# A change to a kernel

A Trainium2 kernel in raw Bass. Each change is traced through the code before it is run; then its result is given, and at the end why.

## The inputs

The reference program's inputs, by name, type and shape:

~~~text
x: float32 [1, 2048, 256]
ctx_1024: float32 [1, 1601, 256]
mask_1x1xSxS2_ik0: int32 [1, 1, 2048, 1601]
L0_attn_Wq: float32 [256, 256]
L0_attn_Wk: float32 [256, 256]
L0_attn_Wv: float32 [256, 256]
L0_attn_q_gamma: float32 [16]
L0_attn_q_beta: float32 [16]
L0_attn_k_gamma: float32 [16]
L0_attn_k_beta: float32 [16]
L0_attn_Wo: float32 [256, 256]
L0_attn_bo: float32 [256]
L0_xattn_Wq: float32 [256, 256]
L0_xattn_bq: float32 [256]
L0_xattn_Wk: float32 [256, 256]
L0_xattn_bk: float32 [256]
L0_xattn_Wv: float32 [256, 256]
L0_xattn_bv: float32 [256]
L0_xattn_Wo: float32 [256, 256]
L0_xattn_bo: float32 [256]
L0_ffn_weight: float32 [256, 256]
L0_ffn_bias: float32 [256]
L1_attn_w_attn: float32 [768, 256]
L1_attn_b_attn: float32 [768]
L1_attn_w_proj: float32 [256, 256]
L1_attn_b_proj: float32 [256]
L1_attn_w_fc: float32 [1024, 256]
L1_attn_b_fc: float32 [1024]
L1_attn_w_mlp_proj: float32 [256, 1024]
L1_attn_b_mlp_proj: float32 [256]
L1_xattn_q_w: float32 [256, 256]
L1_xattn_q_b: float32 [256]
L1_xattn_k_w: float32 [256, 256]
L1_xattn_k_b: float32 [256]
L1_xattn_v_w: float32 [256, 256]
L1_xattn_v_b: float32 [256]
L1_xattn_o_w: float32 [256, 256]
L1_xattn_o_b: float32 [256]
L1_ffn_gate_w: float32 [8, 256]
L1_ffn_gate_bias: float32 [8]
L1_ffn_w1: float32 [8, 512, 256]
L1_ffn_w2: float32 [8, 256, 512]
L1_ffn_w3: float32 [8, 512, 256]
L1_ffn_sw1: float32 [512, 256]
L1_ffn_sw2: float32 [256, 512]
L1_ffn_sw3: float32 [512, 256]
~~~

## The kernel

This version passes the check below. Parts that the changes do not touch are left out, as marked.

~~~python
from contextlib import ExitStack, contextmanager
import numpy as np
import concourse.bass as bass
from concourse import mybir
F32 = mybir.dt.float32
BF16 = mybir.dt.bfloat16
F16 = mybir.dt.float16
F32R = mybir.dt.float32r
I32 = mybir.dt.int32
I16 = mybir.dt.int16
FP8 = mybir.dt.float8e4
ALU = mybir.AluOpType
# ... lines 13 to 16 left out
S = 2048
S2 = 1601
D = 256
H = 16
HD = D // H
# ... lines 22 to 25 left out
HALF = S // 2
KQ = HD * 3
# ... lines 28 to 36 left out
MASKED = -float(2 ** 30)
# ... lines 38 to 44 left out
def phase(nc):
# ... lines 46 to 49 left out
    def sem(name):
        assert len(sems) < PHASE_SEMAPHORES
        sems.append(nc.alloc_semaphore(name=f"{name}_{number}", num=first + len(sems)))
        return sems[-1]
# ... lines 54 to 58 left out
    def __init__(self, eng, sem, start=0):
        self.eng, self.sem, self.n = eng, sem, start
# ... lines 61 to 64 left out
def attention_phase(nc, e, keys, causal, masked, loads, query, key, value, ahead, projection, normed, eps, kept=None,
# ... lines 66 to 68 left out
    slots = []
    for kt, (a, n) in enumerate(k_tiles):
        for half in range(2):
            first = max(0, a - half * HALF) if causal else 0
            if first < HALF:
                slots.append((kt, n, half, first, causal and a // HALF == half, half == 1))
    ns = len(slots)
    units = []
    for t in range(NT):
        cut = tiles((t + 1) * P, CH) if causal else tiles(keys, -(-keys // -(-keys // CH)))
        units += [(t, i, a, w, causal and a + w == (t + 1) * P) for i, (a, w) in enumerate(cut)]
    nu = len(units)
    pieces_max = max(u[1] for u in units) + 1
    M_BANKS, S_FIRST, O_BANK, P_SLOTS = 3, 3, 7, 4
# ... lines 83 to 88 left out
    last_wide = max(i for i, job in enumerate(work) if job[-1] == CH)
    front = ([("cut", i) for i in range(last_wide)] + [("value", t) for t in range(led)]
             + [("cut", i) for i in range(last_wide, len(work))] + [("value", t) for t in range(led, nk)])
    place = {item: f for f, item in enumerate(front)}
    width = [HALF - slot[3] for slot in slots]
    lead = (0.46 if masks_ahead else 0.36 if causal else 0.28 if not masked else 0.21) * sum(width)
    turn = max(n for n in range(ns) if sum(width[n + 1:ns - 2]) >= lead)
    ring = list(range(turn + 1, ns)) + list(range(turn + 1))
# ... lines 97 to 100 left out
    before = {n: share[ring[i - 1]] if i else 0 for i, n in enumerate(ring)}
    early_units = share[ns - 1]
    with ExitStack() as held, phase(nc) as sem:
# ... lines 104 to 106 left out
        stacks = [held.enter_context(nc.sbuf_tensor(f"stack{i}_{number}", [P, 2 * S], F16))[:, :] for i in range(3)]
# ... lines 108 to 111 left out
        s_ready, exp_done, pv_done = sem("s_ready"), sem("exp_done"), sem("pv_done")
# ... lines 113 to 125 left out
        rec_in = [sem(f"rec_in{c}") for c in range(NC)]
        biased, o_weights_in, sums_spread, inverted = sem("biased"), sem("o_weights_in"), sem("sums_spread"), sem("inverted")
        last_scaled, summed, measured, rooted = sem("last_scaled"), sem("summed"), sem("measured"), sem("rooted")
        last_in = [sem(f"last_in{i}") for i in range(2)]
        centre, normed_sem, counted, added = (sem(n) for n in ("centre", "normed", "counted", "added"))
        turned_back, fetched, weights_in = sem("turned_back"), sem("fetched"), sem("weights_in")
        ahead_in = sem("ahead_in")
        if masks_ahead:
            mask_chain, mask_in = sem("mask_chain"), [sem(f"mask_in{i}") for i in range(2)]
        if select:
            selected = sem("selected")
        v_weights, v_source, v_bias = value
        O_PS = e.ps[:, O_BANK, :]
        heads_out = [slots_memory[:, c * S:(c + 1) * S] for c in range(NC)]
        at = NC * S
        w_out = slots_memory[:, at:at + NC * D].rearrange("p (k n) -> p k n", k=NC)
        at += NC * D
        sums = [slots_memory[:, at + c * P:at + c * P + P] for c in range(NC)]
        last_row, shift = sums[0], e.shift
        rec = [stacks[1 + c].bitcast(F32) for c in range(NC)]
        rows_of, heads_of = (P, P - HD), (slice(0, 8), slice(8, H - 1))
        residual = e.x_nat if kept is None else kept
        PAIR_BANKS = (1, 2, 3, 4, 5, 6, O_BANK, 0)
        OPENED = 4
        of_O = e.osb[(H - 1) % 2]
        def out_bank(t):
            return e.ps[:, PAIR_BANKS[t // 2], (t % 2) * D:(t % 2) * D + D]
# ... lines 153 to 158 stand in the diff
        def front_bank(item):
            return e.ps[:, S_FIRST + place[item] % FRONT, :]
        def store(eng, i):
            job, dst, o, a, n = work[i]
            eng.wait_ge(high, i + 1)
            eng.wait_ge(low, i + 1)
            eng.dma_start(dst[8 * o:8 * o + 8, :, :, a:a + n].rearrange("h d s t -> (h d) s t"),
                          parts[:, i % SLOTS, :, 0:n]).then_inc(stored[i % SLOTS], 16)
        def stored_until(eng, count):
            for j in range(SLOTS):
                eng.wait_ge(stored[j], 16 * len(range(j, count, SLOTS)))
        def quarter(j, rows=32):
            return slice(32 * j, 32 * j + rows)
        def group_rows(stack, g, row, rows):
            return stack[g * ROWS + row:g * ROWS + row + rows, :]
        def place_last(eng, half, some):
            eng.wait_ge(last_scaled, 2 * half + 2)
            eng.wait_ge(scaled, 2 * NC)
            two = slice(2 * half, 2 * half + 2)
            for j in some:
                eng.dma_start(heads_out[1][7:P:8, :].rearrange("d (b j c) -> d b j c", j=4, c=P)[:, two, j, :],
                              of_O[quarter(j, HD), :].rearrange("d (b c) -> d b c", c=P)[:, two, :]).then_inc(last_in[half], 16)
        with nc.Block() as block:
            @block.sync
            def _(sp):
                def load(h):
                    b = h % 3
# ... lines 186 to 192 stand in the diff
                            sp.dma_start(group_rows(qs[b], g, row, HD), e.qd[h, :, q_part, :]).then_inc(stack_in[b], 16)
                def set_units(b):
                    if keys % P:
                        sp.wait_ge(pads_set, b + 1)
                    for g in range(2):
                        sp.dma_start(group_rows(ks[b], g, KQ, KM - KQ), e.units).then_inc(units_in, 16)
                def place_max(h):
                    b = h % 3
                    sp.wait_ge(max_chain, MAX_STEPS * (h + 1))
                    if h:
                        sp.wait_ge(max_in, 32 * h)
                    sp.dma_start(e.md.rearrange("s t (b c) -> b (s t) c", b=4), e.mturn).then_inc(max_out, 16)
                    sp.wait_ge(max_out, 16 * (h + 1))
                    for g in range(2):
                        sp.dma_start(group_rows(qs[b], g, KQ, KM - KQ), e.md.rearrange("s t c -> s (t c)")).then_inc(max_in, 16)
                def keep_out(h):
                    sp.wait_ge(o_copied, h + 1)
                    src = e.osb[h % 2]
                    sp.dma_start(e.sd[h].rearrange("(b j c) -> j b c", j=4, c=P),
                                 src[HD:P:32, :].rearrange("j (b c) -> j b c", c=P)).then_inc(o_out[h % 2], 16)
                    for j in range(4):
                        sp.dma_start(heads_out[h // 8][h % 8:P:8, :].rearrange("d (b j c) -> d b j c", j=4, c=P)[:, :, j, :],
                                     src[quarter(j, HD), :].rearrange("d (b c) -> d b c", c=P)).then_inc(o_out[h % 2], 16)
                def heads_stored(count):
                    for b in range(2):
                        sp.wait_ge(o_out[b], 80 * len(range(b, count, 2)))
                def load_sums(c):
                    heads_stored(heads_of[c].stop)
                    if c:
                        sp.wait_ge(parts_set, 5)
                    sp.dma_start(sums[c][0:rows_of[c]], e.sd[heads_of[c]].rearrange("h (a n) -> (h a) n", n=P)).then_inc(sums_in, 16)
                def store_inverse(c):
                    sp.wait_ge(rec_made, c + 1)
# ... lines 226 to 232 stand in the diff
                for dst, src in loads:
                    sp.dma_start(dst, src).then_inc(loaded, 16)
                for dst, src in ahead:
                    sp.dma_start(dst, src).then_inc(ahead_in, 16)
                if reach_of is not None:
                    for c in range(NC):
                        sp.dma_start(stacks[1 + c].bitcast(F32)[:, 0:S2], reach_of[c * P:(c + 1) * P, :]).then_inc(reach_in, 16)
                set_units(0)
                for i in range(0, len(work), 2):
                    store(sp, i)
                    if i == n_first + 2:
                        stored_until(sp, n_first)
                        load(0)
                stored_until(sp, len(work))
                if reach_of is not None:
                    sp.wait_ge(reaches, NC)
                for b in (1, 2):
                    set_units(b)
                load(1)
                for c in range(NC):
                    sp.dma_start(w_out[:, c, :], projection[c * P:(c + 1) * P].rearrange("(h d) o -> d h o", d=HD)).then_inc(o_weights_in, 16)
                place_max(0)
                for h in range(H):
                    if h + 2 < H:
                        load(h + 2)
                    if h:
                        keep_out(h - 1)
                    if h == 14:
                        load_inverse(0)
                    if h + 1 < H:
# ... lines 263 to 268 left out
                    elif h == 11:
# ... lines 270 to 273 left out
                for half in range(2):
                    place_last(sp, half, (0, 1))
                if later:
                    sp.wait_ge(later_in, 16 * len(later))
                sp.wait_ge(ahead_in, 16 * len(ahead))
                sp.wait_ge(pv_done, H * nk)
# ... lines 280 to 291 left out
            def _(pool):
# ... lines 293 to 297 left out
                pool.wait_ge(ahead_in, 16 * len(ahead))
                if v_bias:
                    if loads:
                        pool.wait_ge(loaded, 16 * len(loads))
                    shift = e.bv_row.rearrange("p (h d) -> p h d", h=H)
                    for t, (a, n) in enumerate(k_tiles):
# ... lines 304 to 312 left out
                if masks_ahead:
# ... lines 314 to 322 left out
                    stages = [e.mask_stage[:, i * HALF:(i + 1) * HALF] for i in range(2)]
                    read_by = []
                    def fetch(i):
                        name, t, rows, cut = pieces[i]
# ... lines 327 to 329 left out
                        nc.gpsimd.dma_start(stages[i % 2].bitcast(I32)[0:rows, 0:end - start],
                                            e.d[name][t * P:t * P + rows, start:end]).then_inc(mask_in[i % 2], 16)
                    fetch(0)
                    for i, (name, t, rows, cut) in enumerate(pieces):
# ... lines 334 to 336 left out
                        for a, n in cut:
                            stage = stages[i % 2][0:rows, a - cut[0][0]:a - cut[0][0] + n]
                            if name == "mask":
                                chain.link(nc.gpsimd.tensor_scalar(e.mask_add[:, t, a:a + n], stage.bitcast(I32), 0.0, MASKED,
                                                                   ALU.is_equal, ALU.mult))
                            else:
                                chain.link(nc.gpsimd.tensor_scalar(stage, stage.bitcast(I32), 0.0, None, ALU.is_equal))
                                chain.link(nc.gpsimd.tensor_copy(e.mask_one[0:rows, t, a:a + n], stage, saturate=False))
                        read_by.append(chain.n)
                if select:
                    for h in range(H):
                        for n, (kt, rows, half, first, diagonal, last) in enumerate(slots):
                            if diagonal:
                                pool.wait_ge(exp_done, h * ns + n + 1)
                                crossed = e.prob[(h * nk + kt) % P_SLOTS][:, kt * P:(kt + 1) * P]
                                nc.gpsimd.affine_select(crossed, crossed, [[1, P]], ALU.is_ge, 0.0, base=0,
# ... lines 353 to 356 left out
                    pool.wait_ge(weights_in, 16 * 4)
                    scale_weights(nc, e, scale_next)
            @block.scalar
            def _(act):
                def copy_out(h):
                    act.wait_ge(pv_done, (h + 1) * nk)
                    if h >= 2:
                        act.wait_ge(o_out[h % 2], 80 * (h // 2))
                    nc.scalar.activation(e.osb[h % 2], O_PS, ACT.Copy).then_inc(o_copied, 1)
                def cut_high(i):
                    (w, bias, src), dst, o, a, n = work[i]
                    act.wait_ge(front_made, place["cut", i] + 1)
                    if i >= SLOTS:
                        act.wait_ge(stored[i % SLOTS], 16 * (i // SLOTS))
                    nc.scalar.activation(parts[:, i % SLOTS, 0, 0:n], front_bank(("cut", i))[:, 0:n], ACT.Identity,
                                         bias=0.0 if bias is None else bias[:, o:o + 1]).then_inc(high, 1)
                if loads:
                    act.wait_ge(loaded, 16 * len(loads))
                for kind, i in front:
                    if kind == "cut":
                        cut_high(i)
                    else:
                        n = k_tiles[i][1]
                        act.wait_ge(front_made, place[kind, i] + 1)
                        source = front_bank((kind, i))[0:n, 0:D].rearrange("p (h d) -> p h d", h=H)
                        nc.scalar.activation(e.values[0:n, i, :, 0:HD], source, ACT.Copy).then_inc(v_kept, 1)
                for h in range(H):
# ... lines 384 to 390 stand in the diff
                                             S_PS(g)[0:rows, first:HALF], ACT.Exp,
                                             scale=e.exp_scale[0:rows, layer:layer + 1]).then_inc(exp_done, 1)
                        if n == 0 and h:
                            copy_out(h - 1)
                copy_out(H - 1)
                nc.scalar.activation(e.std, e.eps5.broadcast_to([P, NT]), ACT.Sqrt).then_inc(rooted, 1)
                act.wait_ge(rooted, 1)
                for half in range(2):
                    place_last(act, half, (2, 3))
                for g in range(NT // 4):
                    four = slice(4 * g, 4 * g + 4)
                    act.wait_ge(measured, g + 1)
                    nc.scalar.activation(e.std[:, four], e.mv[:, four, 1], ACT.Sqrt, bias=eps).then_inc(rooted, 1)
                    if kept is not None and g < OPENED // 2:
                        for t in range(4 * g, 4 * g + 4, 2):
                            both = e.ps[:, PAIR_BANKS[t // 2], :].rearrange("p (t c) -> p t c", t=2)
                            nc.scalar.activation(kept[:, t:t + 2, :], both, ACT.Copy)
                    act.wait_ge(centre, 2 * g + 2)
                    for t in range(4 * g, 4 * g + (4 if g < 3 else 2)):
                        nc.scalar.activation(normed[:, t, :], total(t), ACT.Identity, scale=e.rstd[:, t:t + 1],
                                             bias=shift[:, t:t + 1]).then_inc(normed_sem, 1)
                    if g:
                        act.wait_ge(turned_back, 2 * g - 1)
                        nc.scalar.activation(e.xT[:, 0, (g - 1) * CH:g * CH], e.ps[:, PAIR_BANKS[2 * g - 2], :], ACT.Copy)
                act.wait_ge(turned_back, 2 * g + 1)
                nc.scalar.activation(e.xT[:, 0, g * CH:(g + 1) * CH], e.ps[:, PAIR_BANKS[2 * g], :], ACT.Copy)
            @block.tensor
            def _(pe):
# ... lines 419 to 422 left out
                def made(kind, i):
# ... lines 424 to 426 left out
                    if w is None:
                        for t in range(n // P):
                            at, place_of = bank[:, t * P:(t + 1) * P], a // P + t
                            rows = slice(place_of * 2 * D + src * D + o * P, place_of * 2 * D + src * D + (o + 1) * P)
                            nc.tensor.matmul(at, e.rot_own[:, rows], e.ident, start=True, stop=False)
# ... lines 432 to 445 left out
                def unit(h, u):
                    t, piece, a, w, diagonal = units[u]
                    g, b = h * nu + u, h % 3
                    if u == 0:
                        pe.wait_ge(stack_in[b], 192 * (h // 3 + 1))
                    if g >= M_BANKS:
                        pe.wait_ge(unit_used, g - M_BANKS + 1)
                    bank, first = e.ps[:, g % M_BANKS, :], g % 2 * ROWS
                    rows = slice(first, first + KQ)
                    for j in range(4):
                        last = nc.tensor.matmul(bank[quarter(j), 0:w], qs[b][rows, t * P + 32 * j:t * P + 32 * j + 32],
                                                ks[b][rows, a:a + w], start=True, stop=True)
                    last.then_inc(unit_ready, 1)
                def scores(h, n):
                    kt, rows, half, first, diagonal, _ = slots[n]
                    diagonal = diagonal and not select
                    g, b = h * ns + n, h % 3
                    if n == 0:
                        pe.wait_ge(max_in, 32 * (h + 1))
                    if g >= 2:
                        pe.wait_ge(exp_done, g - 1)
                    groups = -(-rows // 32)
                    for bank in range(2):
                        lo, hi = max(first, bank * CH), (bank + 1) * CH
                        if lo >= hi:
                            continue
                        crossed = diagonal and lo == first
                        at = bank * ROWS
# ... lines 474 to 489 stand in the diff
                        for j in range(-(-rows // 32)):
                            last = nc.tensor.matmul(S_PS(g)[quarter(j), lo:hi], e.big16[0:rows, quarter(j)],
                                                    e.mask_one[0:rows, kt, half * HALF + lo:half * HALF + hi],
                                                    start=False, stop=True)
                    last.then_inc(s_ready, 1)
                def product(h, n):
                    kt, rows, _, _, _, _ = slots[n]
                    tile = h * nk + kt
                    pe.wait_ge(exp_done, h * ns + n + 1)
                    if select:
                        pe.wait_ge(selected, tile + 1)
                    if kt == 0 and h:
                        pe.wait_ge(o_copied, h)
                    if tile == 0 and v_bias:
                        pe.wait_ge(v_shifted, nk)
                    weights = e.prob[tile % P_SLOTS].rearrange("p (b j q) -> p b j q", j=4, q=P)
                    for j in range(4):
                        b0 = max(0, -(-(kt - j) // 4)) if causal else 0
                        if b0 == 4:
                            continue
                        end = kt == (12 + j if causal else nk - 1)
                        last = nc.tensor.matmul(O_PS[quarter(j, HD + 1), b0 * P:CH], e.values[0:rows, kt, h, :],
                                                weights[0:rows, b0:4, j, :], start=(kt == 0), stop=end)
                    last.then_inc(pv_done, 1)
                def open_totals(t):
                    bank = e.ps[:, PAIR_BANKS[t // 2], :]
                    nc.tensor.matmul(bank, e.ident, residual[:, t:t + 2, :].rearrange("p t c -> p (t c)"), start=True, stop=False)
# ... lines 517 to 544 left out
                for u in range(all_units):
                    unit(u // nu, u % nu)
# ... lines 547 to 554 left out
                for n in range(2):
                    scores(0, n)
                    if masked:
                        mask_scores(0, n)
                for h in range(H):
                    for n in range(ns):
                        if n + 2 < ns:
                            scores(h, n + 2)
                        elif h + 1 < H:
                            scores(h + 1, n + 2 - ns)
                        turned = h + (1 if n <= turn else 2)
                        now = range(before[n], share[n]) if turned < H else range(0)
                        middle = -(-len(now) // 2)
                        for u in now[:middle]:
                            unit(turned, u)
                        if masked and h * ns + n + 2 < H * ns:
                            mask_scores(h + (n + 2) // ns, (n + 2) % ns)
                        if slots[n][5]:
                            product(h, n)
                        for u in now[middle:]:
                            unit(turned, u)
                pe.wait_ge(o_weights_in, 16 * NC)
                pe.wait_ge(biased, NT)
                pe.wait_ge(unit_used, H * nu)
                pe.wait_ge(scaled, NC)
                open_totals(0)
                pe.wait_ge(o_copied, H)
                pe.wait_ge(parts_set, 6)
                nc.tensor.matmul(e.ps[:, 0, :], last_row, of_O, start=True, stop=True).then_inc(sums_spread, 1)
                pe.wait_ge(exp_done, H * ns)
# ... lines 585 to 601 left out
            def _(dve):
                def cut_low(i):
                    (w, bias, src), dst, o, a, n = work[i]
                    bank = front_bank(("cut", i))[:, 0:n]
                    dve.wait_ge(high, i + 1)
                    if bias is None:
                        nc.vector.tensor_tensor(parts[:, i % SLOTS, 1, 0:n], bank, parts[:, i % SLOTS, 0, 0:n],
                                                ALU.subtract).then_inc(low, 1)
                    else:
                        nc.vector.scalar_tensor_tensor(out=parts[:, i % SLOTS, 1, 0:n], in0=bank, scalar=bias[:, o:o + 1],
                                                       in1=parts[:, i % SLOTS, 0, 0:n], op0=ALU.add,
                                                       op1=ALU.subtract).then_inc(low, 1)
                def unit(h, u):
                    t, piece, a, w, diagonal = units[u]
                    g = h * nu + u
                    dve.wait_ge(unit_ready, g + 1)
                    src = e.ps[:, g % M_BANKS, 0:w]
                    dst = e.mpart[h % 2][:, t, piece:piece + 1]
                    if diagonal:
                        if g >= 3:
                            dve.wait_ge(unit_used, g - 2)
                        nc.vector.tensor_tensor_reduce(out=e.scrap[:, t % 3, 0:w], in0=src, in1=e.scrap[:, 3, CH - w:CH],
                                                       scale=1.0, scalar=-3.0e38, op0=ALU.add, op1=ALU.max,
                                                       accum_out=dst).then_inc(unit_used, 1)
                    elif masked:
                        if g >= 4:
                            dve.wait_ge(unit_used, g - 3)
                        nc.vector.tensor_tensor_reduce(out=e.scrap[:, g % 4, 0:w], in0=src, in1=e.mask_add[:, t, a:a + w],
                                                       scale=1.0, scalar=-3.0e38, op0=ALU.add, op1=ALU.max,
# ... lines 631 to 636 stand in the diff
                        dve.wait_ge(unit_used, (h + 1) * nu)
                        made = nc.vector.tensor_reduce(e.mfin, e.mpart[h % 2][:, :, 0:pieces_max], AX, ALU.max)
                    else:
                        dve.wait_ge(max_chain, MAX_STEPS * h + step)
                    if step == 1:
                        made = nc.vector.tensor_scalar(e.mrest, e.mfin, -1.0 / MAX_UNITS[1], None, ALU.mult)
                    elif step == 2:
                        made = nc.vector.tensor_scalar(high, e.mrest, MAX_UNITS[1] / MAX_UNITS[0], None, ALU.mult)
                    elif step == 3:
                        made = nc.vector.scalar_tensor_tensor(out=low, in0=high, scalar=-MAX_UNITS[0] / MAX_UNITS[1], in1=e.mrest,
                                                              op0=ALU.mult, op1=ALU.add)
                    elif step == 4:
                        if h:
                            dve.wait_ge(max_out, 16 * h)
                        made = nc.vector.transpose(e.mturn, e.mneg)
                    made.then_inc(max_chain, 1)
                def reach(c):
                    if c == 0:
                        dve.wait_ge(reach_in, 16 * NC)
                    nc.vector.tensor_reduce(e.reach[:, c:c + 1], stacks[1 + c].bitcast(F32)[:, 0:S2], AX, ALU.max,
                                            apply_absolute_value=True).then_inc(reaches, 1)
                def scale_ahead():
                    chain = Chain(dve, scale_chain)
                    dve.wait_ge(reaches, NC + 1)
                    bounds, up, down = (m[:, :, 1:4] for m in (e.bounds, e.up, e.down))
                    product, bias = (e.reach[:, a:a + 6].rearrange("p (k i) -> p k i", k=2) for a in (2, 8))
                    chain.link(nc.vector.tensor_tensor(e.reach[:, 0:1], e.reach[:, 0:1], e.reach[:, 1:2], ALU.max))
# ... lines 664 to 673 left out
                def scale(c):
                    dve.wait_ge(rec_in[c], 16 * NC)
                    for a in range(0, S, HALF):
                        nc.vector.tensor_tensor(heads_out[c][:, a:a + HALF], heads_out[c][:, a:a + HALF],
                                                rec[c][:, a:a + HALF], ALU.mult).then_inc(scaled, 1)
                def invert_last(b):
                    if b == 0:
                        dve.wait_ge(sums_spread, 1)
                    turn = e.scrap_last[:, b * P:(b + 1) * P]
                    nc.vector.reciprocal(turn, e.ps[:, 0, chunks[b]]).then_inc(inverted, 1)
                    dve.wait_ge(inverted, b + 1)
                    nc.vector.tensor_tensor(of_O[:, chunks[b]], of_O[:, chunks[b]], turn, ALU.mult).then_inc(last_scaled, 1)
# ... lines 686 to 701 left out
                    nc.vector.scalar_tensor_tensor(out=shift[:, four], in0=e.mv[:, four, 0], scalar=-1.0, in1=e.rstd[:, four],
                                                   op0=ALU.mult, op1=ALU.mult).then_inc(centre, 1)
                def keep_turned(g):
                    dve.wait_ge(turned_back, 2 * g + 2)
                    nc.vector.tensor_copy(e.xT[:, 1, g * CH:(g + 1) * CH], e.ps[:, PAIR_BANKS[2 * g + 1], :])
                if keys % P:
                    for b in range(3):
                        nc.vector.memset(ks[b][:, keys:nk * P], 1.0).then_inc(pads_set, 1)
                for m in e.mpart:
                    nc.vector.memset(m, -3.0e38).then_inc(parts_set, 1)
                nc.vector.memset(e.values[:, :, :, HD], 1.0).then_inc(parts_set, 1)
                nc.vector.memset(O_PS, 0.0).then_inc(parts_set, 1)
                if causal:
                    nc.vector.memset(e.scrap[:, 3, 0:CH - P], 0.0).then_inc(diagonal_set, 1)
                    nc.vector.tensor_copy(e.scrap[:, 3, CH - P:], e.upper16).then_inc(diagonal_set, 1)
                if loads:
                    dve.wait_ge(loaded, 16 * len(loads))
                for i in range(len(work)):
                    cut_low(i)
                    if reach_of is not None and i in (5, 7):
                        reach((i - 5) // 2)
                dve.wait_ge(parts_set, 4)
                if causal:
                    dve.wait_ge(diagonal_set, 2)
                for u in range(nu):
                    unit(0, u)
                for h in range(1, H):
# ... lines 729 to 735 stand in the diff
                            nc.vector.memset(sums[1], 1.0).then_inc(parts_set, 1)
# ... lines 737 to 742 stand in the diff
                invert(1)
                scale(1)
                chunks = [slice(b * P, (b + 1) * P) for b in range(4)]
                for b in range(4):
                    invert_last(b)
                measure(0)
                centre_of(0)
                measure(1)
                centre_of(1)
                measure(2)
                centre_of(2)
                keep_turned(0)
                measure(3)
                centre_of(3)
                for t in range(NT - 2, NT):
                    dve.wait_ge(centre, 8)
                    nc.vector.tensor_scalar(normed[:, t, :], total(t), e.rstd[:, t:t + 1], shift[:, t:t + 1],
                                            ALU.mult, ALU.add).then_inc(normed_sem, 1)
                for g in range(1, 4):
                    keep_turned(g)
def to_powers(nc, chain, bounds, up, down, factor):
    chain.link(nc.vector.tensor_scalar(up.bitcast(I32), bounds.bitcast(I32), 0x7F800000, None, ALU.bitwise_and))
    chain.link(nc.vector.tensor_scalar(up, up, factor, LEAST_UP, ALU.mult, ALU.max))
    chain.link(nc.vector.reciprocal(down, up))
def scale_weights(nc, e, number):
    for i, bias in enumerate((e.bq_col, e.bk_col)):
        weights, factor = e.w_a[:, :, i * D:(i + 1) * D], e.down[:, i, number:number + 1]
        nc.gpsimd.tensor_scalar(weights, weights, factor, None, ALU.mult)
        nc.gpsimd.tensor_scalar(bias, bias, factor, None, ALU.mult)
def rope_phase(nc, e, more, arena_end, product_names, bias_names):
    G = 4
    N = G * 2 * H
    groups = NT // G
    ROW = G * 2 * D
    with phase(nc) as sem, nc.sbuf_tensor(f"turning_{nc.next_id()}", [P, 4 * ROW + 4 * P], F32) as turning:
# ... lines 778 to 788 left out
        later += [(wide[:, i * P:(i + 1) * P], e.d[n]) for i, n in enumerate(("masked", "upper"))]
# ... lines 790 to 796 left out
        biases = [(bias_cols[:, 6 * k + 2 * i:6 * k + 2 * i + 2], src) for i, pair in enumerate(bias_names) for k, src in enumerate(pair)]
        def ps_rows(g):
            return e.ps[:, (g % 2) * G:(g % 2) * G + G, :].rearrange("p t (r d) -> p (t r) d", d=HD)
        def heads(ap, g):
            return ap[:, g * ROW:(g + 1) * ROW].rearrange("p (r h d) -> p r h d", h=H, d=HD)
        def table(ap, g, dims):
            rows = ap.rearrange("p t a d -> p (t a) d")[:, 2 * G * g:2 * G * (g + 1), dims]
            return rows.unsqueeze(2).broadcast_to([P, 2 * G, H, dims.stop - dims.start])
        low, high = slice(0, HD // 2), slice(HD // 2, HD)
        factors = e.factors
        with nc.Block() as block:
            @block.sync
            def _(sp):
                for i, name in enumerate(("L0_attn_Wq", "L0_attn_Wk")):
                    sp.dma_start(e.w_a[:, :, i * D:(i + 1) * D], e.d[name].rearrange("(k p) o -> p k o", p=P)).then_inc(w_in, 16)
                for g, (a, n) in enumerate(tiles(S, CH)):
# ... lines 813 to 815 left out
                for k in range(2):
                    for i, pair in enumerate(product_names):
# ... lines 818 to 827 left out
            def _(pe):
# ... lines 829 to 840 left out
            def _(act):
# ... lines 842 to 846 left out
                for g in range(groups):
# ... lines 848 to 855 left out
                    if g == 1:
                        act.wait_ge(tables, 2)
                        for half in range(2):
                            some = slice(half * NT, (half + 1) * NT)
# ... lines 860 to 862 left out
            def _(pool):
# ... lines 864 to 881 left out
            def _(dve):
# ... lines 883 to 888 left out
                nc.vector.tensor_reduce(e.r_inv[0][:, 0:NC * 2 * H], per_head, AX, ALU.add).then_inc(inverse, 1)
                dve.wait_ge(inverse, 1)
                nc.vector.scalar_tensor_tensor(out=per_head, in0=e.r_inv[0][:, 0:NC * 2 * H].unsqueeze(2).broadcast_to([P, NC * 2 * H, HD]),
# ... lines 892 to 924 left out
                def rotate(g):
# ... lines 926 to 928 left out
                    own, pairs = heads(y[g % 2], 0), y[g % 2].rearrange("p (r h d two) -> p r h d two", h=H, d=HD // 2, two=2)
                    nc.vector.tensor_tensor(heads(e.rot_own, g), own, table(e.rot_cos, g, slice(0, HD)), ALU.mult).then_inc(rotated, 1)
# ... lines 931 to 944 left out
                for i, dst in enumerate((e.big16, e.upper16)):
                    nc.vector.tensor_copy(dst, wide[:, i * P:(i + 1) * P])
                nc.vector.tensor_copy(e.lower16.rearrange("p k c -> p (k c)"), wide[:, 2 * P:])
def fp8_phase(nc, e, prefetch, scale_next):
    groups = NT // 4
    with phase(nc) as sem:
# ... lines 951 to 972 left out
        with nc.Block() as block:
            @block.sync
            def _(sp):
# ... lines 976 to 984 left out
            def _(pool):
# ... lines 986 to 990 left out
            def _(pe):
# ... lines 992 to 1009 left out
                def turn(g):
# ... lines 1011 to 1022 left out
                for g in range(groups):
                    turn(g)
            @block.scalar
            def _(act):
# ... lines 1027 to 1048 left out
            def _(dve):
# ... lines 1050 to 1060 left out
                def quantise(which_pair):
                    two = []
                    for i, (src, dst, which) in enumerate(pairs[which_pair]):
                        n = src.shape[1]
                        two.append((src, dst, which, e.v_quant[i][:, 0:n], e.m_quant[i][:, 0:n]))
                    def both(step):
                        for k, piece in enumerate(two):
# ... lines 1068 to 1136 left out
def mlp_phase(nc, e, eps, prefetch, scale_next):
    nf = FF // P
    with phase(nc) as sem:
        up_ready, act_done, down_ready, ahead, ahead_chain = (sem(n) for n in (
            "up_ready", "act_done", "down_ready", "ahead", "ahead_chain"))
# ... lines 1142 to 1145 left out
        with nc.Block() as block:
# ... lines 1147 to 1150 left out
            def _(sp):
# ... lines 1152 to 1158 left out
            def _(pool):
                chain = Chain(pool, ahead_chain)
                for t in range(NT):
                    chain.link(nc.gpsimd.tensor_tensor(e.x_nat[:, t, :], e.x_nat[:, t, :], e.middle[:, t, :], ALU.add))
                    nc.gpsimd.tensor_tensor(e.x_nat[:, t, :], e.x_nat[:, t, :], e.b_row, ALU.add).then_inc(ahead, 1)
# ... lines 1164 to 1166 left out
            def _(pe):
# ... lines 1168 to 1186 left out
                def turn(g):
# ... lines 1188 to 1196 left out
                for i, (a, n) in enumerate(chunks):
# ... lines 1198 to 1200 left out
                turn(0)
                turn(1)
                down(len(chunks) - 1)
                turn(2)
                turn(3)
            @block.scalar
            def _(act):
# ... lines 1208 to 1239 left out
            def _(dve):
                def measure(g, some):
                    for t in range(4 * g + some.start, 4 * g + some.stop):
                        dve.wait_ge(down_ready, t + 1)
                        dve.wait_ge(ahead, t + 1)
# ... lines 1245 to 1278 left out
def moe_phase(nc, e):
# ... lines 1280 to 1284 left out
    with phase(nc) as sem, nc.sbuf_tensor(f"w2_{nc.next_id()}", [P, E * ni * D], F32) as w2_memory, \
# ... lines 1286 to 1315 left out
        with nc.Block() as block:
            shape3, shape4 = [P, NT, E], [P, NT, E, E]
            @block.sync
            def _(sp):
# ... lines 1320 to 1349 left out
            def _(pool):
# ... lines 1351 to 1377 left out
            def _(pe):
# ... lines 1379 to 1494 left out
            def _(act):
# ... lines 1496 to 1510 left out
                for i in range(PAIR_TILES + 1):
                    if i < PAIR_TILES:
# ... lines 1513 to 1515 left out
                        elif i == 0:
# ... lines 1517 to 1546 left out
            def _(dve):
                chain = Chain(dve, chain_sem)
                def gate_step(n):
                    spread = [P, 2, NT, E]
                    rival, own = e.g_b.unsqueeze(2).broadcast_to(shape4), e.g_b.unsqueeze(3).broadcast_to(shape4)
# ... lines 1552 to 1561 left out
                    elif n == 1:
                        chain.link(nc.vector.tensor_tensor(e.g_eq, rival, own, ALU.is_equal))
                        chain.link(nc.vector.tensor_tensor(pairs, pairs, e.below.unsqueeze(1).broadcast_to([P, NT, E * E]), ALU.mult))
                        chain.link(nc.vector.tensor_tensor(e.g_gt, rival, own, ALU.is_gt))
                    elif n == 2:
# ... lines 1567 to 1571 left out
                    elif n == 3:
# ... lines 1573 to 1586 left out
                    elif n == 4:
# ... lines 1588 to 1597 left out
                    elif n <= 6:
                        half = slice((n - 5) * NT, (n - 4) * NT)
                        of_slot = [P, NT, P]
                        nc.vector.tensor_tensor(slot_is[:, half, :], e.slot_numbers.unsqueeze(1).broadcast_to(of_slot),
                                                e.place_slot16[:, half].unsqueeze(2).broadcast_to(of_slot),
                                                ALU.is_equal).then_inc(rows_set, 1)
                    elif n == 7:
# ... lines 1605 to 1612 left out
                    elif n == 8:
# ... lines 1614 to 1649 left out
                for c in range(2):
                    for i in range(2 if c == 0 else 0, ni):
# ... lines 1652 to 1654 left out
                        elif c == 0 and i == ni - 1:
# ... lines 1656 to 1658 left out
                        elif c and i < 3:
# ... lines 1660 to 1729 left out
def build(nc, dram, out):
    e = Env()
    e.d, e.out = dram, out
    with ExitStack() as ctx, ExitStack() as early:
        def sb(name, cols, dt=F32, rows=P, until=ctx):
            return until.enter_context(nc.sbuf_tensor(name, [rows, cols], dt))[:, :]
        def dr(name, shape, dt):
            return nc.dram_tensor(name, shape, dt, kind="Internal").ap()
        e.qd, e.kd = (dr(n, (H, HD, 2, S), F16) for n in ("q_parts", "k_parts"))
        e.md, e.units = dr("max_parts", (2, NT, P), F16), dr("max_units", (2, S), F16)
        e.xd, e.yd = dr("tokens", (S, D), F32), dr("pairs_out", (2 * S, D), F32)
        e.sd, e.rd = dr("sums", (H, S), F32), dr("sums_inverse", (H, S), F32)
# ... lines 1742 to 1748 left out
        values = sb("vall", NT * H * (HD + 1))
        e.vall = natural(values[:, 0:NT * D])
        e.values = values.rearrange("p (t h d) -> p t h d", t=NT, h=H)
# ... lines 1752 to 1787 left out
        e.mask_one = arena[:, at:at + NT2 * S // 4].bitcast(FP8).rearrange("p (t n) -> p t n", t=NT2)
# ... lines 1789 to 1811 left out
        e.hT = [take(FF // P * CH).rearrange("p (f n) -> p f n", n=CH) for _ in range(2)]
# ... lines 1813 to 1833 left out
        e.pair_h = [take_v(INTER) for _ in range(2)]
        e.pair_hT = [take_v(INTER).rearrange("p (i n) -> p i n", n=P) for _ in range(2)]
# ... lines 1836 to 1840 left out
        e.g_p, e.g_b = (take_v(NT * E).rearrange("p (t x) -> p t x", t=NT) for _ in range(2))
        e.chosen, e.chosen_of = (take_v(2 * NT * E).rearrange("p (s t x) -> p s t x", s=2, t=NT) for _ in range(2))
# ... lines 1843 to 1848 left out
        e.place_tile, e.place_slot = (take_v(2 * NT).bitcast(I32) for _ in range(2))
        e.place_tile16, e.place_slot16 = (take_v(NT).bitcast(BF16) for _ in range(2))
# ... lines 1851 to 1854 left out
        e.token_rows, e.pair_row, e.pair_missing = (take_v(PAIR_TILES) for _ in range(3))
# ... lines 1856 to 1859 left out
        def expert_loads():
# ... lines 1861 to 1864 left out
            loads += [(dst, dram[name][E * rows:NE * rows, :].rearrange("(k p) o -> p k o", p=P))
                      for dst, name, rows in ((e.sw1, "moe_w1", D), (e.sw3, "moe_w3", D), (e.sw2, "moe_w2", INTER))]
# ... lines 1867 to 1881 left out
        def cross(names, masked, layer, later=(), prefetch=()):
            wo, bo = names[6:]
            attention_phase(nc, e, S2, False, masked, [],
# ... lines 1885 to 1922 left out
def constants():
    f = np.float32
    rows, cols = np.arange(P)[:, None], np.arange(P)[None, :]
# ... lines 1926 to 1929 left out
    return {
        "ident": np.eye(P, dtype=f), "masked": f(MASKED) * np.eye(P, dtype=f),
        "upper": np.where(cols > rows, f(MASKED), f(0)),
        "lower": np.where(rows > cols, f(MASKED), f(0)),
# ... lines 1934 to 1964 left out
~~~

## The check

Each version is built for the chip and then run in the instruction-level simulator with its race detector on. The run must end, and the outputs must be finite and agree with the reference within bounds. A version can fail by a data race, a semaphore race, a deadlock, NaN or inf, wrong values, a read of memory that it has not written, or a refusal by the build. The simulator fills memory that was never written with NaN and refuses most reads of bytes that still belong to an earlier tile.

## Change 1, to the kernel above

~~~diff
--- before.py
+++ after.py
@@ -153,6 +153,9 @@
         def total(t):
             return out_bank(t) if t < 2 * OPENED else residual[:, t, :]
         MAX_STEPS = 5
+        by_dve = (2, 8, 14, 20) if masked else ()
+        own = [n for n in range(ns) if n not in by_dve]
+        scored, piece_masked = (sem("scored"), sem("piece_masked")) if masked else (None, None)
         def S_PS(g):
             first = S_FIRST + 2 * (g % 2)
             return e.ps[:, first:first + 2, :].rearrange("p a b -> p (a b)")
@@ -186,7 +189,7 @@
                     if keys % P and h < 3:
                         sp.wait_ge(pads_set, b + 1)
                     if h >= 3:
-                        sp.wait_ge(s_ready, (h - 2) * ns)
+                        sp.wait_ge(s_ready, (h - 2) * len(own))
                     for row, (k_part, q_part) in zip(range(0, KQ, HD), ((0, 0), (0, 1), (1, 0))):
                         for g in range(2):
                             sp.dma_start(group_rows(ks[b], g, row, HD)[:, 0:keys], e.kd[h, :, k_part, 0:keys]).then_inc(stack_in[b], 16)
@@ -226,7 +229,7 @@
                     sp.dma_start(e.rd[8 * c:8 * c + 8].rearrange("h (a n) -> (h a) n", n=P), sums[c]).then_inc(rec_out, 16)
                 def load_inverse(c):
                     sp.wait_ge(rec_out, 16 * (c + 1))
-                    sp.wait_ge(s_ready, (14 + c) * ns)
+                    sp.wait_ge(s_ready, (14 + c) * len(own))
                     for a in range(0, S, HALF):
                         src = e.rd[8 * c:8 * c + 8, a:a + HALF].unsqueeze(0).broadcast_to([HD, 8, HALF])
                         sp.dma_start(rec[c][:, a:a + HALF], src).then_inc(rec_in[c], 16)
@@ -384,7 +387,10 @@
                     for n, (kt, rows, half, first, diagonal, last) in enumerate(slots):
                         g = h * ns + n
                         tile = h * nk + kt
-                        act.wait_ge(s_ready, g + 1)
+                        if n in by_dve:
+                            act.wait_ge(piece_masked, h * len(by_dve) + by_dve.index(n) + 1)
+                        else:
+                            act.wait_ge(s_ready, h * len(own) + own.index(n) + 1)
                         if tile >= P_SLOTS:
                             act.wait_ge(pv_done, tile - P_SLOTS + 1)
                         nc.scalar.activation(e.prob[tile % P_SLOTS][0:rows, half * HALF + first:(half + 1) * HALF],
@@ -474,16 +480,20 @@
                         for j in range(groups):
                             last = nc.tensor.matmul(S_PS(g)[quarter(j), lo:hi], ks[b][at:at + KM, kt * P + 32 * j:kt * P + 32 * j + 32],
                                                     qs[b][at:at + KM, half * HALF + lo:half * HALF + hi],
-                                                    start=True, stop=not (crossed or masked))
+                                                    start=True, stop=not (crossed or masked and n not in by_dve))
                         if crossed:
                             for j in range(groups):
                                 own = at + 32 * (j % 2)
                                 last = nc.tensor.matmul(S_PS(g)[quarter(j), lo:lo + P], e.ident16[at:at + ROWS, own:own + 32],
                                                         e.lower16[at:at + ROWS, j // 2, :], start=False, stop=True)
-                    if not masked:
+                    if n in by_dve:
+                        last.then_inc(scored, 1)
+                    elif not masked:
                         last.then_inc(s_ready, 1)
                 def mask_scores(h, n):
                     kt, rows, half, first, diagonal, _ = slots[n]
+                    if n in by_dve:
+                        return
                     g = h * ns + n
                     for bank in range(2):
                         lo, hi = bank * CH, (bank + 1) * CH
@@ -631,6 +641,18 @@
                                                        accum_out=dst).then_inc(unit_used, 1)
                     else:
                         nc.vector.tensor_reduce(dst, src, AX, ALU.max).then_inc(unit_used, 1)
+                def mask_piece(h, i):
+                    n = by_dve[i]
+                    kt, rows, half, _, _, _ = slots[n]
+                    dve.wait_ge(scored, h * len(by_dve) + i + 1)
+                    nc.vector.scalar_tensor_tensor(out=S_PS(h * ns + n)[0:rows], in0=e.mask_one[0:rows, kt, half * HALF:(half + 1) * HALF],
+                                                   scalar=MASKED, in1=S_PS(h * ns + n)[0:rows], op0=ALU.mult, op1=ALU.add).then_inc(piece_masked, 1)
+                def unit_of_step(h, u):
+                    for i, n in enumerate(by_dve):
+                        ahead = 1 if n - 2 <= turn else 2
+                        if h - ahead >= 0 and before[n - 2] == u:
+                            mask_piece(h - ahead, i)
+                    unit(h, u)
                 def finish_max(h, step):
                     high, low = (e.mneg[:, i * NT:(i + 1) * NT] for i in range(2))
                     if step == 0:
@@ -729,7 +751,7 @@
                     for u in range(nu):
                         if u < MAX_STEPS:
                             finish_max(h - 1, u)
-                        unit(h, u)
+                        unit_of_step(h, u)
                         if h == 1 and u == MAX_STEPS and reach_of is not None:
                             scale_ahead()
                         if h == 12 and u == MAX_STEPS:
@@ -737,6 +759,10 @@
                             invert(0)
                 for step in range(MAX_STEPS):
                     finish_max(H - 1, step)
+                for h in range(H - 2, H):
+                    for i, n in enumerate(by_dve):
+                        if h + (1 if n - 2 <= turn else 2) >= H:
+                            mask_piece(h, i)
                 scale(0)
                 nc.vector.tensor_copy(last_row.rearrange("p (j r) -> p j r", j=4),
                                       e.ident.rearrange("p (j r) -> p j r", j=4)[:, :, HD:HD + 1].broadcast_to([P, 4, P // 4])).then_inc(parts_set, 1)
~~~

### Trace

1. Hunks in order.
   - New names `by_dve`, `own`, and semaphores `scored`, `piece_masked`, which exist only when `masked`.
   - `load` and `load_inverse` count `s_ready` in units of `len(own)`.
   - The exp loop waits on `piece_masked` for four slots and on a renumbered `s_ready` for the others.
   - `scores` changes its stop flag and increments `scored`; `mask_scores` returns early for those slots.
   - The vector engine gains `mask_piece` (`e.mask_one`, PSUM of `S_PS`) and `unit_of_step`, which calls it before chosen units.
   - The unit loop calls `unit_of_step`.
   - A tail loop runs the remaining pieces after the last `finish_max`.

2. Shapes. `cross` passes S2 = 1601 keys and `causal` False. That gives 13 key tiles (twelve of 128 rows, one of 65), two halves each, so ns = 26. Slots 2, 8, 14, 20 are (kt 1, 4, 7, 10; half 0), all with rows = 128 and first = 0. `own` has 22 entries. In an unmasked phase `by_dve` is empty, `len(own)` equals ns, `own.index(n)` equals n, and `n in by_dve` is False before the None semaphores are touched. That phase keeps its old counts.

3. Does the name `own` collide? In `scores`, `own = at + 32 * (j % 2)` makes it local there, and that function reads it only after that assignment. The `act` loop and `load` read the outer list. In `unit_of_step`, `ahead` is local, and `turn` and `before` come from the enclosing function. `turn` inside `invert_last` is local to that function. No printed clash.

4. Semaphore budget: `assert len(sems) < PHASE_SEMAPHORES`, whose value is left out. The masked phase adds two. A phase with `masks_ahead` allocates `mask_chain` and two `mask_in`, and one with `select` adds `selected`. If, as the separate lead constants suggest, those belong to another phase, that phase already needs more than the masked one now does. The printed lines show no overflow.

5. Is the new operation legal and equal in value? `scalar_tensor_tensor(out=S_PS[0:rows], in0=mask_one..., scalar=MASKED, in1=S_PS[0:rows])` has one PSUM input, one SBUF fp8 input and an fp32 PSUM output. The Trainium skill's PSUM page allows at most one PSUM tensor input and wants 4-byte writes; both hold. The two inputs are not both in SBUF, so the vector page's different-quadrant hang does not apply. Shapes are [128, 1024] on all three. The old matmul used `big16` from the "masked" constant, MASKED times the identity, against `mask_one` with rows kt and columns `half * HALF + lo`. The new slice is the same rows and columns, so the sum is MASKED·mask + score in fp32 as before.

6. Who writes `mask_one` before the vector engine reads it? The pool writes it under `masks_ahead`. The masked phase's vector `unit` already reads `e.mask_add`, written by the same loop, with no printed wait in `unit`. The lead expression treats `masks_ahead` as a case separate from `masked`, which puts the writer in an earlier phase's Block. The call arguments that settle it are left out.

7. Stop flag: `not (crossed or masked and n not in by_dve)` parses as crossed or (masked and not by_dve). For slot 2 it is `stop=True`; for slot 3 it stays False and `mask_scores` closes the group. `last.then_inc(scored, 1)` sits after both banks and all four quarters. The TensorE page states that matmuls complete in program order, so one increment covers all eight.

8. PSUM hazards. g = 26h + n is even for every piece, so all pieces use banks 3 and 4. The chain for slot g runs: matmul → `scored` → vector write → `piece_masked` → exp → `exp_done` → `scores(g + 2)`, which waits `exp_done, g - 1`, that is g - 2 + 1 for its own g. While the piece runs, the scalar engine can be on g - 1 in banks 5 and 6, and the tensor engine on g + 1 there, banks 0 to 2 or O_BANK 7. Exp of g - 2 was required before `scores(g)`. No bank is shared by two engines.

9. Order of pieces on the vector engine. With lead factor 0.21, 0.21·26 = 5.46, so 23 - n >= 6 and turn = 17. The ring is 18..25, 0..17. Steps n - 2 are 0, 6, 12 (ahead 1) and 18 (ahead 2). `before[18]` is 0. The others are `share` at ring positions 7, 13 and 19. nu = 16·4 = 64 (pieces of at most 401). `share` is computed in left-out lines; if roughly proportional, those are about 20, 34 and 49, distinct and below 64.
   - Loop h=1: u=0 gives head -1, skipped. u=`early_units`: piece (0,0), then (0,1), (0,2).
   - Loop h=2: u=0 gives (0,3), then (1,0), (1,1), (1,2).
   - Loop h=15: (13,3), (14,0), (14,1), (14,2).
   - Tail: h=14 only i=3 since 14+2>=16; h=15 all four.
   That is 64 pieces, each once, in the order in which `scored` counts 1..64.

10. Would another turn break it? With turn = 11 (the 0.46 factor) step 12 becomes ring position 0: loop h gives (h-2,2), (h-2,3), (h-1,0), (h-1,1); the tail gives (14,2), (14,3), (15,all). Still in order.

11. Can a piece wait for something behind it? At step n - 2 the tensor engine issues `scores(h, n)` and only then units from `before[n - 2]`. The vector engine runs the piece just before that unit, after units already issued. First trip: `scores(0,2)` waits `exp_done` 1, met by slot 0 through `s_ready` 1. Then `scored` 1 lets piece (0,0) run, and unit (1, early) follows on both engines.

12. Waits inside the vector loop. `finish_max(h-1, 4)` waits `max_out, 16*(h-1)`, the move by `place_max(h-2)`. That had to finish before `scores(h-2,0)`, and this point is near step 20 of head h - 2. Before piece (h-2,3) only step 0 stands, which waits on the vector engine's own `unit_used`. `invert(0)` at h = 12, u = 5 comes after piece (10,3) and before (11,0). The sync engine's part in it is partly left out, but no piece due behind it is needed by heads up to 10.

13. Tail: `finish_max(15, ...)` precedes piece (14,3), and releases `place_max(15)`, which `scores(15,0)` needs. The sync engine reaches `place_max(15)` after `load_inverse(0)`, waiting `s_ready` 14·22 = 308, all of heads 0..13. Those need piece (13,3), done in loop 15. `scale(0)` and `invert(1)` now stand behind the pieces, and the tensor engine waits for `scaled` only after its head loop. No cycle.

14. Do the rescaled `s_ready` waits still protect stacks? `load(3)` waits 22, met by slot 25's mask matmul of head 0, later in tensor order than every score of head 0, including slots 2, 8, 14, 20. `load_inverse(1)` waits 330, head 14's last slot. The scalar side: head 1 slot 3 waits 22 + own.index(3) + 1 = 25, and the tensor engine has then incremented 22 + slots 0, 1, 3 = 25. Slot 25 of head 15 waits 352 = 16·22. Lines 263 to 273 and 280 to 291 are left out; no other `s_ready` wait is visible.

15. Weighing. Riskiest is the in-place vector write to banks 3 and 4, closed by `dve.wait_ge(scored, ...)` before it and `act.wait_ge(piece_masked, ...)` after it. The remaining doubt lies in the left-out `share` values and semaphore limit. The forecast is a pass.

Verdict before the run: it passes the check (chance of passing: 87 in 100).

### Result

The version passed the check. It also gave the right result on a Trainium2 chip.

## Why change 1 passed

A near version failed with a semaphore race:

~~~text
SemaphoreRace: Activation (I-13884) waits for semaphore $207 s_ready_13215 >= 21, which can be met by DVE (I-28410) (incremented it to 21) and also by PE (I-16291) (incremented it to 22): on hardware the wait may pass after either.
~~~

From that version to this one:

~~~diff
--- before.py
+++ after.py
@@ -155,5 +155,6 @@
         MAX_STEPS = 5
         by_dve = (2, 8, 14, 20) if masked else ()
-        scored = sem("scored") if masked else None
+        own = [n for n in range(ns) if n not in by_dve]
+        scored, piece_masked = (sem("scored"), sem("piece_masked")) if masked else (None, None)
         def S_PS(g):
             first = S_FIRST + 2 * (g % 2)
@@ -189,5 +190,5 @@
                         sp.wait_ge(pads_set, b + 1)
                     if h >= 3:
-                        sp.wait_ge(s_ready, (h - 2) * ns)
+                        sp.wait_ge(s_ready, (h - 2) * len(own))
                     for row, (k_part, q_part) in zip(range(0, KQ, HD), ((0, 0), (0, 1), (1, 0))):
                         for g in range(2):
@@ -229,5 +230,5 @@
                 def load_inverse(c):
                     sp.wait_ge(rec_out, 16 * (c + 1))
-                    sp.wait_ge(s_ready, (14 + c) * ns)
+                    sp.wait_ge(s_ready, (14 + c) * len(own))
                     for a in range(0, S, HALF):
                         src = e.rd[8 * c:8 * c + 8, a:a + HALF].unsqueeze(0).broadcast_to([HD, 8, HALF])
@@ -387,5 +388,8 @@
                         g = h * ns + n
                         tile = h * nk + kt
-                        act.wait_ge(s_ready, g + 1)
+                        if n in by_dve:
+                            act.wait_ge(piece_masked, h * len(by_dve) + by_dve.index(n) + 1)
+                        else:
+                            act.wait_ge(s_ready, h * len(own) + own.index(n) + 1)
                         if tile >= P_SLOTS:
                             act.wait_ge(pv_done, tile - P_SLOTS + 1)
@@ -643,5 +647,5 @@
                     dve.wait_ge(scored, h * len(by_dve) + i + 1)
                     nc.vector.scalar_tensor_tensor(out=S_PS(h * ns + n)[0:rows], in0=e.mask_one[0:rows, kt, half * HALF:(half + 1) * HALF],
-                                                   scalar=MASKED, in1=S_PS(h * ns + n)[0:rows], op0=ALU.mult, op1=ALU.add).then_inc(s_ready, 1)
+                                                   scalar=MASKED, in1=S_PS(h * ns + n)[0:rows], op0=ALU.mult, op1=ALU.add).then_inc(piece_masked, 1)
                 def unit_of_step(h, u):
                     for i, n in enumerate(by_dve):
~~~

The rule comes from the message: a wait must not be one that can be met by an increment of one engine and also, in its place, by an increment of another engine that nothing orders with it.

In the near version the vector engine's piece and the tensor engine's mask matmuls both incremented `s_ready`, and the scalar engine waited `g + 1`. For head 0, slot 20 that is 21. `scores(0, 21)` waits only `exp_done` 20, meaning slots 0 to 19. The tensor engine can therefore finish slot 21 while slot 20 is still being masked, and its increment could supply the 21. The message names that pair: DVE to 21, PE to 22. Exp could then read slot 20 before its mask was added (likely; no run shows that value).

Here `.then_inc(piece_masked, 1)` moves the vector increment away. In the printed code `s_ready` is raised only by the tensor engine, whose matmuls complete in program order (TensorE page). `piece_masked` is raised only by the vector engine, in the order (head, piece).

The waits follow: `by_dve.index(n) + 1` gives 4 for slot 20 of head 0, and `own.index(n) + 1` gives 18 for slot 21. `load` and `load_inverse` count `len(own)` = 22 per head, and no head's count is reached before its slot 25. Each in-place write waits on `scored`, as it did in the near version, and the exp of that slot waits on `piece_masked`, so the matmuls, the write and the exp are ordered.

The trace in hindsight. The forecast was right. Step 14 decided most, with recounted values 22, 25, 308 (step 13), 330 and 352 all correct; steps 9, 11 and 13 give the 64 pieces in order without a cycle. The gap is emphasis: the trace never says outright that each of `s_ready` and `piece_masked` now has a single incrementing engine, and step 15 ranks the in-place PSUM write first, while the near version failed on the count. Steps 4, 6, 9, 12 and 14 leaned on left-out lines (the semaphore limit, the writer of `mask_one`, `share`, the sync engine's part in the inversion, other `s_ready` waits). The pass settles these for the simulated run, and the chip run gave the right result.

To carry over. When part of a sequence moves to another engine, check whether both engines still raise one counted semaphore with nothing ordering them; if they are split, recount every wait on the old semaphore, including the buffer-reuse waits of the loads.
